# A change to a kernel

A Trainium2 kernel in raw Bass. Each change is traced through the code before it is run; then its result is given, and at the end why.

## The inputs

From the reference program:

~~~python
kernel_name = 'mk_decoder_preln_d1_seqx_r2_4d5424'
~~~

The reference program's inputs, by name, type and shape:

~~~text
x: float32 [4, 1024, 512]
ctx_1024: float32 [4, 64, 512]
L0_attn_W_qkv: float32 [512, 3072]
L0_attn_W_out: float32 [1024, 512]
L0_xattn_Wq: float32 [512, 512]
L0_xattn_Wk: float32 [512, 512]
L0_xattn_Wv: float32 [512, 512]
L0_xattn_Wo: float32 [512, 512]
L0_xattn_bo: float32 [512]
L0_xattn_Wbeta: float32 [16, 512]
L0_xattn_bbeta: float32 [16]
L0_xattn_Walpha: float32 [16, 512]
L0_xattn_balpha: float32 [16]
L0_xattn_gq: float32 [32]
L0_xattn_bq: float32 [32]
L0_xattn_gk: float32 [32]
L0_xattn_bk: float32 [32]
L0_ffn_router_w: float32 [512, 8]
L0_ffn_router_b: float32 [8]
L0_ffn_we_gate: float32 [8, 512, 512]
L0_ffn_we_up: float32 [8, 512, 512]
L0_ffn_we_down: float32 [8, 512, 512]
~~~

## The kernel

This version passes the check below. Parts that the changes do not touch are left out, as marked.

~~~python
from contextlib import ExitStack
import concourse.bass as bass
from concourse import mybir
import numpy as np
F32 = mybir.dt.float32
F32R = mybir.dt.float32r
BF16 = mybir.dt.bfloat16
I32 = mybir.dt.int32
U32 = mybir.dt.uint32
ALU = mybir.AluOpType
ACT = mybir.ActivationFunctionType
AXX = mybir.AxisListType.X
P = 128
B, T, D = 4, 1024, 512
TOK = B * T
NT = TOK // P
ET = D // P
H, HD = 16, 64
SCALE = HD ** -0.5
assert SCALE == 0.125
GH = 4
G = H // GH
QT = T // P
GW = 3 * GH * HD
WCOLS = ET * GW
XH, XD = 16, 32
TC = 64
CT = B * TC // P
NE = 8
BLK = 256
REG = TOK + BLK
NBLK = (2 * TOK) // BLK + NE - 1
NTAB = NBLK + 3
EPS = 1e-5
EPS_NORM = 1e-12
HW = D + 4
# ... lines 37 to 39 left out
def program(nc, io):
    dram = {}
    def scratch(name, shape, dt):
        dram[name] = nc.dram_tensor("scr_" + name, shape, dt).ap()
        return dram[name]
    scratch("xnT", (B, D, T), F32)
    scratch("kc", (B * TC, D), F32)
    scratch("vc", (B * TC, D), F32)
    scratch("ba", (2 * XH, B * TC), F32)
    scratch("mem", (B, XH, XD, XD), F32)
    scratch("attT", (NT, P, 8 * P), F32)
    scratch("rinv", (B * QT, 2, 8 * P), F32)
    scratch("hs", (NE * REG + BLK, HW), F32)
    with ExitStack() as keep:
        early = {
            "xT": keep.enter_context(nc.sbuf_tensor("early_xT", [P, 2, ET, T], F32R)),
            "wq": keep.enter_context(nc.sbuf_tensor("early_wq", [P, 2, ET, 2 * P], F32R)),
            "wv": keep.enter_context(nc.sbuf_tensor("early_wv", [P, 2, ET, GH * HD], F32R)),
            "stage": keep.enter_context(nc.sbuf_tensor("early_stage", [P, 3, ET * D], F32)),
# ... lines 59 to 64 stand in the diff
                "v2": first.enter_context(nc.sbuf_tensor("scan_v", [P, TC, XD // 2], F32)),
                "ab": first.enter_context(nc.sbuf_tensor("scan_ab", [P, 2, TC], F32)),
# ... lines 67 to 82 stand in the diff
    def __enter__(self):
        return self
    def __exit__(self, *a):
        self.ctx.__exit__(*a)
        if a[0] is None:
            self.nc.clear_and_free_semaphores(self.sems)
            self.nc.all_engine_barrier()
    def sb(self, name, shape, dt=F32):
        return self.ctx.enter_context(self.nc.sbuf_tensor(self.name + name, shape, dt))
    def ps(self, name, shape, dt=F32):
        return self.ctx.enter_context(self.nc.psum_tensor(self.name + name, shape, dt))
    def sem(self, name):
        self.sems.append(self.nc.alloc_semaphore(self.name + name))
        return self.sems[-1]
def wait_alone(eng, sem, value, counter):
    eng.wait_ge(sem, value)
    eng.sem_inc(counter, 1)
class Chain:
    def __init__(self, eng, sem, base=0, counter=None):
        self.eng, self.sem, self.base, self.n, self.counter = eng, sem, base, 0, counter
# ... lines 103 to 106 left out
    def sync(self):
        if self.counter is None:
            self.eng.wait_ge(self.sem, self.base + self.n)
        else:
            wait_alone(self.eng, self.sem, self.base + self.n, self.counter)
# ... lines 112 to 114 left out
def context_phase(nc, io, dram, scan, early):
    with Room(nc, "c_") as rm:
        xT, wq, wv, ident = early["xT"], early["wq"], early["wv"], early["ident"]
        cos, sin = early["stage"][:, 1, 0:T], early["stage"][:, 1, T:2 * T]
        keys = scan["keys"][:, :].rearrange("p (c d) -> p c d", c=CT)
# ... lines 120 to 128 left out
        ctx = rm.sb("ctx", [P, CT, D])
# ... lines 130 to 144 left out
        s_x = [rm.sem(f"x{i}") for i in range(QT)]
        s_raw = [rm.sem(f"raw{i}") for i in range(2)]
        s_whi = rm.sem("whi")
        s_wlo = rm.sem("wlo")
        s_bn = rm.sem("bn")
        s_mv = rm.sem("mv")
        s_sd = rm.sem("sd")
        s_rstd = rm.sem("rstd")
        s_xn = rm.sem("xn")
        s_xt = rm.sem("xt")
# ... lines 155 to 157 left out
        s_ctx = rm.sem("ctx")
# ... lines 159 to 162 left out
        s_tab = rm.sem("tab")
# ... lines 164 to 177 left out
        block = rm.ctx.enter_context(nc.Block())
        @block.sync
        def _(sp):
            def load_x(t):
                sp.dma_start(xt[:, t, :], io["x"][t * P:(t + 1) * P, :]).then_inc(s_x[t], 16)
            def weights(dst, src, sem):
                sp.dma_start(dst[:, :, :], io[src].rearrange("(e p) n -> p e n", p=P)).then_inc(sem, 16)
            load_x(0)
            sp.dma_start(ident[:, :], io["ident"]).then_inc(s_id, 16)
            load_x(1)
            sp.dma_start(ctx[:, :, :], io["ctx"].rearrange("(t p) d -> p t d", p=P)).then_inc(s_ctx, 16)
            load_x(2)
            weights(wvc, "wvT", s_wvc)
            load_x(3)
            weights(wg, "wgT", s_wg)
            sp.dma_start(gb[:, :], io["gbias"].partition_broadcast(P)).then_inc(s_wg, 16)
            load_x(4)
            weights(wk, "wkT", s_wk)
            for t in range(5, QT):
                load_x(t)
            sp.dma_start(cos, io["cos"]).then_inc(s_cs, 16)
            sp.dma_start(sin, io["sin"]).then_inc(s_cs, 16)
            for c in range(CT):
                sp.wait_ge(s_v, c + 1)
                sp.dma_start(dram["vc"][c * P:(c + 1) * P, :], vn[:, c, :]).then_inc(s_out, 16)
            sp.wait_ge(s_gc, CT)
            sp.dma_start(dram["ba"][:, :], gT[:, :]).then_inc(s_out, 16)
            sp.wait_ge(s_out, 16 * (CT + 1))
        @block.gpsimd
        def _(gp):
            gp.memset(eps[:, :], EPS).then_inc(s_eps, 1)
            gp.memset(scl[0:64, :], SCALE).then_inc(s_eps, 1)
            gp.wait_ge(s_eps, 2)
            gp.memset(scl[64:P, :], 1.0).then_inc(s_eps, 1)
            gp.wait_ge(s_ctx, 16)
            gp.dma_start(raw[:, 0, :], io["wqk"][0]).then_inc(s_raw[0], 16)
            gp.dma_start(raw[:, 1, :], io["wv"][0]).then_inc(s_raw[1], 16)
            for i, w in enumerate((wq, wv)):
                gp.wait_ge(s_whi, i + 1)
                gp.tensor_tensor(w[:, 1, :, :].rearrange("p e n -> p (e n)"), raw[:, i, :],
                                 w[:, 0, :, :].rearrange("p e n -> p (e n)").bitcast(F32),
                                 ALU.subtract).then_inc(s_wlo, 1)
        @block.scalar
        def _(act):
# ... lines 222 to 272 left out
        def _(pe):
            def turn_x(t):
# ... lines 275 to 280 left out
                mm.then_inc(s_xt, 1)
# ... lines 282 to 329 left out
        @block.vector
        def _(dve):
            ch = Chain(dve, s_dve)
            def stats(t):
                dve.wait_ge(s_x[t], 16)
                dve.bn_stats(bst[:, :], xt[:, t, :]).then_inc(s_bn, 1)
                dve.wait_ge(s_bn, t + 1)
                dve.bn_aggr(mv[:, t % 2, :], bst[:, :]).then_inc(s_mv, 1)
                dve.wait_ge(s_mv, t + 1)
            def normalise(t):
                dve.wait_ge(s_sd, t + 1)
                dve.reciprocal(rstd[:, t % 2:t % 2 + 1], sd[:, t % 2:t % 2 + 1]).then_inc(s_rstd, 1)
                dve.wait_ge(s_rstd, t + 1)
                if t >= 2:
                    dve.wait_ge(s_xt, t - 1)
                dve.tensor_scalar(xn[:, t % 2, :], xt[:, t, :], mv[:, t % 2, 0:1],
                                  rstd[:, t % 2:t % 2 + 1], ALU.subtract, ALU.mult).then_inc(s_xn, 1)
            def low(t):
                dve.wait_ge(s_xhi, t + 1)
                cols = slice(t * P, (t + 1) * P)
                dve.tensor_tensor(xT[:, 1, :, cols], pX[t % 2][:, :].rearrange("p (e t) -> p e t", e=ET),
                                  xT[:, 0, :, cols].bitcast(F32), ALU.subtract).then_inc(s_xlo, 1)
            stats(0)
            for t in range(QT):
                if t + 1 < QT:
                    stats(t + 1)
                normalise(t)
                if t:
                    low(t - 1)
                if t == 4:
                    for c in range(CT):
                        dve.wait_ge(s_G, c + 1)
                        dve.tensor_tensor(gt[:, c, :], (pG, pV[1])[c][:, 0:2 * XH], gb[:, :], ALU.add).then_inc(s_g1, 1)
            for c in range(CT):
                dve.wait_ge(s_g2, c + 1)
# ... lines 365 to 372 stand in the diff
        cos, sin = stage[:, 1, 0:T], stage[:, 1, T:2 * T]
        tmp = stage[:, 2, :].rearrange("p (c r n) -> p c r n", c=2, r=2)
        part = rm.sb("part", [P, 2, 512])
        xt = rm.sb("xt", [P, 2, ET, P])
        bst = rm.sb("bst", [P, 6])
        mv = rm.sb("mv", [P, 2])
        nw = rm.sb("nw", [P, 5])
        rot = early["rot"]
# ... lines 381 to 391 left out
        ident = early["ident"]
        mask = rm.sb("mask", [P, T], BF16)
        M, sp1 = (scan["keys"][:, k * D:(k + 1) * D].rearrange("p (i j) -> p i j", j=XD) for k in range(2))
        coef = rm.sb("coef", [P, XD // 2])
        keys, sq = scan["keys"], xt[:, :, :, :].rearrange("p a e t -> p (a e t)")
# ... lines 397 to 399 left out
        S = [rm.ps(f"S{i}", [P, T // (1 + i)]) for i in range(2)]
        PT = [rm.ps(f"PT{i}", [P, 512]) for i in range(2)]
        O = rm.ps("O", [P, 512])
        Z = [rm.ps(f"Z{i}", [P, 512]) for i in range(2)]
        s_const = rm.sem("const")
        s_key = rm.sem("key")
        s_kvar = rm.sem("kvar")
        s_ksd = rm.sem("ksd")
        s_kn = rm.sem("kn")
        s_kst = rm.sem("kst")
        s_k2 = rm.sem("k2")
        s_pool = rm.sem("pool")
        s_sc = rm.sem("sc")
        s_mem = rm.sem("mem")
        s_load = [rm.sem(f"load{i}") for i in range(2)]
        s_xload = [rm.sem(f"xload{i}") for i in range(2)]
        s_high = rm.sem("high")
        s_wlow = rm.sem("wlow")
        s_xlow = rm.sem("xlow")
        s_zfull = rm.sem("zfull")
        s_zfree = rm.sem("zfree")
        s_rm = rm.sem("rm")
        s_radd = rm.sem("radd")
        s_rhi = rm.sem("rhi")
        s_rot = rm.sem("rot")
        s_vhi = rm.sem("vhi")
        s_stack = [rm.sem(f"stack{i}") for i in range(2)]
        s_sfull = rm.sem("sfull")
        s_nb = rm.sem("nb")
        s_exp = rm.sem("exp")
# ... lines 430 to 435 left out
        s_ofree = rm.sem("ofree")
        s_ost = [rm.sem(f"ost{i}") for i in range(4)]
        s_rst = rm.sem("rst")
        s_sumT = rm.sem("sumT")
        s_sums = rm.sem("sums")
        s_wm = [rm.sem(f"wm{k}") for k in range(6)]
        s_wmhi = rm.sem("wmhi")
        s_wmlo = rm.sem("wmlo")
# ... lines 444 to 446 left out
        s_flo = rm.sem("flo")
        s_scan = rm.sem("scan")
        s_x = [rm.sem(f"x{i}") for i in range(2)]
        s_bn = rm.sem("bn")
        s_mv = rm.sem("mv")
        s_rstd = rm.sem("rstd")
        s_xn = rm.sem("xn")
        s_xt = rm.sem("xt")
        s_xs = rm.sem("xs")
        s_xst = [rm.sem(f"xst{i}") for i in range(2)]
        NG = B * G
        U = NG * GH * QT
        GU = GH * QT
        NPAIR = U // 2
# ... lines 461 to 576 left out
                return xT[:, 0, e, cols], xT[:, 1, e, cols]
            w = wq if p[0] == "wq" else wv
            return (w[:, 0, :, :].rearrange("p e n -> p (e n)"), w[:, 1, :, :].rearrange("p e n -> p (e n)"))
        def x_rows(z):
            return (z[1] // (G * GH // 2)) if z[0] == "q" else z[1] // G
        def x_piece(p):
# ... lines 583 to 591 stand in the diff
                i, sl = hg // 2, hg % 2
                if hg >= 2:
                    sp.wait_ge(s_sfull, QT * (hg - 1))
                for r in range(4):
                    if r == 0:
                        sp.wait_ge(s_rhi, 4 * (i + 1))
                    if r == 2:
                        sp.wait_ge(s_rot, 4 * (i + 1))
# ... lines 600 to 606 left out
            def store(k):
# ... lines 608 to 610 left out
                sp.wait_ge(s_ofree, k + 1)
                sp.dma_start(dram["attT"][t:t + 2, o * HD:(o + 1) * HD, f * P:(f + 1) * P]
                             .rearrange("a d t -> d a t"),
                             ot[:, k % 4, :].rearrange("d (a t) -> d a t", a=2)).then_inc(s_ost[k % 4], 16)
            def store_sums(b):
                sp.wait_ge(s_sums, b + 1)
                sp.dma_start(dram["rinv"][b * QT:(b + 1) * QT, :, :].rearrange("q a (f p) -> (q a f) p", p=P),
                             rT[:, :]).then_inc(s_rst, 16)
            def fetch_tile(m):
                if m >= 2:
                    sp.wait_ge(s_xst[m % 2], 32 * (m // 2))
                if m >= QT and m % QT < 2:
                    sp.wait_ge(s_xlow, xcount[("x", m // QT, 0)])
                sp.dma_start(xt[:, m % 2, :, :].rearrange("p e t -> p (e t)"), io["x"][T + m * P:T + (m + 1) * P, :]).then_inc(s_x[m % 2], 16)
            def store_tile(m, a):
                b, t = m // QT + 1, m % QT
                sp.wait_ge(s_xs, 2 * m + a + 1)
                sp.dma_start(dram["xnT"][b:b + 1, a * 2 * P:(a + 1) * 2 * P, t * P:(t + 1) * P]
                             .rearrange("o (e p) t -> p (o e) t", p=P), xt[:, m % 2, 2 * a:2 * a + 2, :]).then_inc(s_xst[m % 2], 16)
            def load_piece(b):
                for i in range(2):
                    sp.wait_ge(s_xst[i], 16 * QT * b)
                sp.dma_start(source(("x", b, 0)), x_piece(("x", b, 0))).then_inc(s_xload[0], 16)
            for half in range(2):
                for b in range(B):
# ... lines 636 to 639 left out
                    sp.dma_start(scan["v2"][dst, :, :], v[:, half]).then_inc(s_scan, 16)
                    for a in range(2):
                        sp.dma_start(scan["ab"][dst, a, :], dram["ba"][a * XH:(a + 1) * XH, rows]
                                     ).then_inc(s_scan, 16)
            stack(0)
            stack(1)
            sp.wait_ge(s_kn, 1)
            sp.dma_start(dram["kc"].rearrange("(c p) d -> p c d", p=P),
                         keys[:, :].rearrange("p (c d) -> p c d", c=CT)).then_inc(s_kst, 16)
            fetch_tile(0)
            sp.wait_ge(s_kst, 16)
            for half in range(2):
                for b in range(B):
                    p0 = half * B * XH + b * XH
                    sp.dma_start(scan["k2"][p0:p0 + XH, :, :],
                                 dram["kc"][b * TC:(b + 1) * TC, :].rearrange("t (h j) -> h t j", h=XH)
                                 ).then_inc(s_k2, 16)
            def load_front(j):
                i = NG * GH // 2 - 1
                if j == 0:
                    for k in range(2):
                        sp.wait_ge(s_xst[k], 16 * QT * (B - 1))
                    for k in range(4):
                        sp.wait_ge(s_ost[k], 16 * NPAIR // B // 4)
                    sp.wait_ge(s_rst, 16)
                    sp.wait_ge(s_zfull, zi[("q", i, 3)] + 1)
                else:
                    sp.wait_ge(s_radd, 4 * (i + 1))
                sp.dma_start(front_rows(j), dram["attT"][j:j + 1, :, :].rearrange("o p (f t) -> p (o f) t", t=P)
                             ).then_inc(s_first[j], 16)
                for a in range(2):
                    sp.dma_start(front_sums(j)[a * 64:(a + 1) * 64, :],
                                 dram["rinv"][j, a:a + 1, :].rearrange("a n -> (a n)").partition_broadcast(64)
                                 ).then_inc(s_first[j], 16)
            for u in range(U + 6):
                if u == U + 3:
                    store_sums(B - 1)
# ... lines 677 to 686 left out
                for a in range(2):
                    if tile_in(u, 11 + 4 * a) is not None:
                        store_tile(tile_in(u, 11 + 4 * a), a)
                if u % (GU * G) == GU * (G - 1) and u // (GU * G) + 1 < B:
                    load_piece(u // (GU * G) + 1)
            sp.wait_ge(s_rst, 16 * B)
            for i in range(4):
# ... lines 694 to 701 stand in the diff
                    gp.wait_ge(s_xst[i], 16 * QT * p[1])
                return x_piece(p)
            def load_x(b):
                gp.wait_ge(s_rot, 4 * (b * G * GH // 2 - 1) + 2)
                gp.dma_start(source(("x", b, 3)), x_rows_of(("x", b, 3))).then_inc(s_xload[1], 16)
            def load(k):
                p = by_raw[k]
                if k >= 2:
                    q = by_raw[k - 2]
                    if q[0] == "x":
                        gp.wait_ge(s_xlow, xcount[q])
                    else:
                        gp.wait_ge(s_wlow, wcount[q])
                if p[0] == "x":
                    src = x_rows_of(p)
                elif p[0] == "wq":
                    src = io["wqk"][pair_of(p[1])]
                else:
                    src = io["wv"][p[1] % G]
                gp.dma_start(source(p), src).then_inc(s_load[k % 2], 16)
            def low(p):
                if p[0] != "x":
                    hi, lo = target(p)
                    gp.wait_ge(s_high, pidx[p] + 1)
                    gp.tensor_tensor(lo, source(p), hi.bitcast(F32), ALU.subtract).then_inc(s_wlow, 1)
# ... lines 727 to 734 left out
            gp.wait_ge(s_pool, 1)
            gp.affine_select(out=mask[:, T - P:T], in_=mask[:, T - P:T], compare_op=ALU.is_ge, fill=MASKED,
                             base=0, pattern=[[-1, P]], channel_multiplier=1).then_inc(s_pool, 1)
            def rope_add(i, c):
                gp.wait_ge(s_zfree, zi[("q", i, 2 * c + 1)] + 1)
                gp.tensor_tensor(tmp[:, c, 0, :], tmp[:, c, 0, :], part[:, 0, :], ALU.subtract).then_inc(s_radd, 1)
                gp.tensor_tensor(tmp[:, c, 1, :], tmp[:, c, 1, :], part[:, 1, :], ALU.add).then_inc(s_radd, 1)
            def rope_low(i, c):
                cols = slice(c * 512, (c + 1) * 512)
                for r in range(2):
                    gp.wait_ge(s_rhi, 4 * i + 2 * c + r + 1)
                    gp.tensor_tensor(rot[:, 2 + r, cols], tmp[:, c, r, :], rot[:, r, cols].bitcast(F32),
                                     ALU.subtract).then_inc(s_rot, 1)
            rs = Chain(gp, s_rstd)
            rs.step(gp.memset(nw[:, 4:5], -0.5))
            def norm_tile(m):
                gp.wait_ge(s_mv, m + 1)
# ... lines 752 to 757 left out
                gp.tensor_scalar(xt[:, m % 2, :, :], xt[:, m % 2, :, :], mv[:, 0:1], nw[:, 3:4], ALU.subtract,
                                 ALU.mult).then_inc(s_xn, 1)
# ... lines 760 to 766 left out
            def load_next():
                last = NG * GH // 2 - 1
                gp.wait_ge(s_zfree, zi[("q", last, 3)] + 1)
                gp.wait_ge(s_rot, 4 * (last + 1))
                gp.wait_ge(s_wlow, len(wcount))
                for sl in range(2):
                    gp.wait_ge(s_stack[sl], 192 * (last + 1))
                for k in range(6):
                    gp.dma_start(stage[:, k // 2, k % 2 * T:(k % 2 + 1) * T],
                                 io["wmem"][k // 3][:, k % 3 * T:(k % 3 + 1) * T]).then_inc(s_wm[k], 16)
            def context_start():
                gp.wait_ge(s_scan, 16 * 24)
                gp.wait_ge(s_k2, 16 * 8)
# ... lines 780 to 802 left out
            def tail_low(k):
                gp.wait_ge(s_wmhi, k + 1)
                gp.tensor_tensor(xT[:, 1, k, :], tail(k), xT[:, 0, k, :].bitcast(F32),
                                 ALU.subtract).then_inc(s_wmlo, 1)
            def at_turn(u):
                return u // GU % G == G - 1 and u // (GU * G) + 1 < B and u % GU < QT
            for u in range(U + 2):
# ... lines 810 to 820 left out
                if b < B and w == 6:
# ... lines 822 to 836 left out
                    context_row(ROWS_AT.index(u))
                if u == ROWS_AT[-1] + 2:
                    for a in range(2):
                        gp.dma_start(dram["mem"][:, :, a * half:(a + 1) * half, :].rearrange("b h i j -> (b h) (i j)"),
                                     M[a * 64:(a + 1) * 64, :, :].rearrange("p i j -> p (i j)")).then_inc(s_mem, 16)
            gp.wait_ge(s_mem, 32)
# ... lines 843 to 850 stand in the diff
                return pe.matmul(out, lhs(1), rhs(0), start=False, stop=stop)
            def z_ready(z):
                if zi[z] >= 2:
                    pe.wait_ge(s_zfree, zi[z] - 1)
                if z[0] in ("q", "v"):
                    w = ("wq" if z[0] == "q" else "wv", z[1])
                    if w in wcount:
                        pe.wait_ge(s_wlow, wcount[w])
            def x_ready(z, e):
                x = ("x", x_rows(z), z[2] // 2 * 2 + e // 2)
                if x in xcount and z[2] % 2 == 0 and e % 2 == 0:
                    pe.wait_ge(s_xlow, xcount[x])
# ... lines 863 to 884 left out
            def scores(u):
# ... lines 886 to 889 left out
                if u >= 2:
                    pe.wait_ge(s_exp, u - 1)
# ... lines 892 to 898 left out
                mm.then_inc(s_sfull, 1)
            def turn(u):
                qt = tile_of(u)
                k = pt_index(u)
                pe.wait_ge(s_exp, u + 1)
# ... lines 904 to 912 left out
            def values(k):
# ... lines 914 to 916 left out
                if k:
                    pe.wait_ge(s_ofree, k)
# ... lines 919 to 933 left out
            def turn_tile(u, m, a):
                if m + a:
                    pe.wait_ge(s_xs, 2 * m + a)
                pe.wait_ge(s_xn, m + 1)
                if values_done(u):
                    pe.wait_ge(s_ofree, values_done(u))
# ... lines 940 to 942 left out
                mm.then_inc(s_xt, 1)
            def values_at(u, k):
                for a in range(2):
                    for lag in range(1, 4):
                        if tile_in(u, 9 + 4 * a + lag) is not None:
                            pe.wait_ge(s_xs, 2 * tile_in(u, 9 + 4 * a + lag) + a + 1)
                for lag in range(1, 4):
                    if sums_turn(u - lag) is not None:
                        pe.wait_ge(s_sums, sums_turn(u - lag) + 1)
                values(k)
            def turn_sums(b, out):
                pe.wait_ge(s_exp, GU * G * (b + 1))
# ... lines 955 to 974 left out
            for u in range(U + 6):
# ... lines 976 to 979 left out
                if u == U + 2:
                    last = U // QT * PER - 1
                    pe.wait_ge(s_ptlo, last - (last - LATE) % 4 + 1)
                    turn_sums(B - 1, Z[0][:, 0:P])
                fill(u, 0)
                if sums_turn(u) is not None:
                    pe.wait_ge(s_ofree, values_done(u))
                    turn_sums(sums_turn(u), O[:, 2 * P:3 * P])
                for a in range(2):
                    if tile_in(u, 9 + 4 * a) is not None:
                        turn_tile(u, tile_in(u, 9 + 4 * a), a)
                if 2 <= u < U + 2:
                    turn(u - 2)
# ... lines 993 to 1000 stand in the diff
                if p in ridx:
                    act.wait_ge(s_load[ridx[p] % 2], 16 * (ridx[p] // 2 + 1))
                else:
                    act.wait_ge(s_xload[p[2] // 3], 16 * p[1])
                if p[0] == "x" and p[1]:
                    act.wait_ge(s_zfull, zi[("q", p[1] * G * GH // 2 - 1, p[2] // 2 * 2 + 1)] + 1)
# ... lines 1007 to 1010 left out
                act.activation(hi, source(p), ACT.Copy).then_inc(s_high, 1)
            def rope_high(i, c):
                act.wait_ge(s_radd, 4 * i + 2 * c + 2)
# ... lines 1014 to 1016 left out
                for r in range(2):
                    act.activation(rot[:, r, c * 512:(c + 1) * 512], tmp[:, c, r, :],
                                   ACT.Copy).then_inc(s_rhi, 1)
            def v_high(n, j):
# ... lines 1021 to 1023 left out
                act.activation(v2[:, n % 2, 2 * j:2 * j + 2, :, 0, :],
                               zbank(("v", n, j))[:, :].rearrange("p (t h d) -> p t h d", t=2, h=GH),
                               ACT.Copy).then_inc(s_vhi, 1)
            def exps(u):
                act.wait_ge(s_nb, u + 1)
# ... lines 1029 to 1033 left out
                act.activation(pb[u % 2][:, 0:cols], S[u % 2][:, slice(*score_columns(u))], ACT.Exp,
                               bias=nmax[:, u % GU:u % GU + 1], scale=-1.0,
                               accum_out=rsum[:, b % 2, col:col + 1]).then_inc(s_exp, 1)
# ... lines 1037 to 1049 left out
            def key_root(k):
                act.wait_ge(s_kvar, k + 1)
                act.activation(kst[1], kst[0], ACT.Sqrt).then_inc(s_ksd, 1)
            def tail_high(k):
                act.wait_ge(s_wm[k], 16)
# ... lines 1055 to 1069 left out
            for u in range(U + 6):
# ... lines 1071 to 1077 left out
                        high(p)
                for i, c in rope_turn(u):
                    rope_high(i, c)
                for n, j in ends(v_steps(u - 1), 8):
                    v_high(n, j)
                if u in TAIL_HIGH:
# ... lines 1084 to 1091 stand in the diff
            def per_head(x):
                return x.unsqueeze(2).broadcast_to([P, CH, XD])
            def per_dim(x):
                return x.unsqueeze(1).broadcast_to([P, CH, XD])
            def key_variance():
                ch.step(dve.tensor_reduce(kst[0], heads(keys[:, :]), AXX, ALU.add))
# ... lines 1098 to 1101 left out
                dve.tensor_scalar(kst[0], kst[0], 1.0 / XD, EPS, ALU.mult, ALU.add).then_inc(s_kvar, 1)
            def key_norm():
                dve.wait_ge(s_ksd, 1)
                ch.step(dve.reciprocal(kst[2], kst[1]))
                ch.step(dve.tensor_tensor(heads(keys[:, :]), heads(keys[:, :]), per_head(kst[2]), ALU.mult))
            def key_affine():
                dve.wait_ge(s_const, 32)
                ch.step(dve.tensor_tensor(heads(keys[:, :]), heads(keys[:, :]), per_dim(gk), ALU.mult))
                ch.step(dve.tensor_tensor(heads(keys[:, :]), heads(keys[:, :]), per_dim(bk), ALU.add))
            def key_length():
                ch.step(dve.tensor_tensor(sq, keys[:, :], keys[:, :], ALU.mult))
                dve.tensor_reduce(kst[0], heads(sq), AXX, ALU.add).then_inc(s_kvar, 1)
            def key_unit():
                dve.wait_ge(s_ksd, 2)
                ch.step(dve.tensor_scalar(kst[2], kst[1], EPS_NORM, None, ALU.max))
                ch.step(dve.reciprocal(kst[3], kst[2]))
                dve.tensor_tensor(heads(keys[:, :]), heads(keys[:, :]), per_head(kst[3]), ALU.mult
                                  ).then_inc(s_kn, 1)
            def x_low(p):
                k = pidx[p]
                hi, lo = target(p)
                dve.wait_ge(s_high, k + 1)
                dve.tensor_tensor(lo, source(p), hi.bitcast(F32), ALU.subtract).then_inc(s_xlow, 1)
            def rope_mult(i, j):
# ... lines 1126 to 1130 left out
                if i:
                    dve.wait_ge(s_rot, 4 * i - 2 + 2 * c)
                if a and i + c:
                    dve.wait_ge(s_radd, 4 * i + 2 * c)
                out = (tmp[:, c, 0, :], tmp[:, c, 1, :]) if a == 0 else (part[:, 0, :], part[:, 1, :])
                dve.tensor_tensor(out[0], zbank(z)[:, :], first[:, cols], ALU.mult).then_inc(s_rm, 1)
                dve.tensor_tensor(out[1], zbank(z)[:, :], second[:, cols], ALU.mult).then_inc(s_zfree, 1)
            def tile_stats(m):
                dve.wait_ge(s_x[m % 2], 16 * (m // 2 + 1))
                dve.bn_stats(bst[:, :], xt[:, m % 2, :, :].rearrange("p e t -> p (e t)")).then_inc(s_bn, 1)
                dve.wait_ge(s_bn, m + 1)
                if m:
                    dve.wait_ge(s_xn, m)
                dve.bn_aggr(mv[:, :], bst[:, :]).then_inc(s_mv, 1)
            def tile_out(m, a):
                dve.wait_ge(s_xt, 2 * m + a + 1)
                dve.tensor_copy(xt[:, m % 2, 2 * a:2 * a + 2, :].rearrange("p e t -> p (e t)"),
                                O[:, 2 * P:4 * P]).then_inc(s_xs, 1)
            def v_low(n, j):
                dve.wait_ge(s_vhi, 4 * n + j + 1)
# ... lines 1151 to 1154 left out
            def rowmax(u):
                cols = (tile_of(u) + 1) * P
                dve.wait_ge(s_sfull, u + 1)
                sc = S[u % 2][:, slice(*score_columns(u))]
                dve.tensor_tensor_reduce(out=sc, in0=sc, in1=mask[:, T - cols:T], scale=-1.0, scalar=-MASKED,
                                         op0=ALU.add, op1=ALU.min,
                                         accum_out=nmax[:, u % GU:u % GU + 1]).then_inc(s_nb, 1)
# ... lines 1162 to 1171 left out
            def sums(b):
                dve.wait_ge(s_sumT, b + 1)
                if b:
                    dve.wait_ge(s_rst, 16 * b)
                turned = O[:, 2 * P:3 * P] if b + 1 < B else Z[0][:, 0:P]
                dve.reciprocal(rT[:, :], turned).then_inc(s_sums, 1)
            def out_add(k):
# ... lines 1179 to 1183 left out
                if k >= 4:
                    dve.wait_ge(s_ost[k % 4], 16 * (k // 4))
                dve.tensor_tensor(ot[:, k % 4, :].rearrange("d (a t) -> d a t", a=2),
                                  O[0:HD, :].rearrange("d (a t) -> d a t", a=4)[:, 0:4:3, :],
                                  otmp[:, :].rearrange("d (a t) -> d a t", a=2), ALU.add).then_inc(s_ofree, 1)
            def front_low(j):
                dve.wait_ge(s_fhi, j + 1)
                dve.tensor_tensor(front[:, j, 1, :, :], front_rows(j), front[:, j, 0, :, :].bitcast(F32),
                                  ALU.subtract).then_inc(s_flo, 1)
# ... lines 1193 to 1203 left out
            for u in range(U + 6):
# ... lines 1205 to 1207 left out
                if u == 0:
                    dve.wait_ge(s_pool, 2)
# ... lines 1210 to 1218 left out
                if u == U + 2:
                    sums(B - 1)
# ... lines 1221 to 1228 left out
                for i, j in ends(q_steps(u - 1), 4):
                    if j == 3:
                        rope_mult(i, j)
                if sums_turn(u) is not None:
                    sums(sums_turn(u))
                for a in range(2):
                    if tile_in(u, 9 + 4 * a) is not None:
# ... lines 1236 to 1241 stand in the diff
    def sb(self, name, shape, dt=F32):
        return self.room.sb(self.name + name, shape, dt)
    def ps(self, name, shape, dt=F32):
# ... lines 1245 to 1280 stand in the diff
    return early["wq" if a == 0 else "wv"][:, :, :, :].rearrange("p k e n -> p (k e n)")
def pad(eng, dram, route, zero, e):
    z = eng.value_load(route["tab"][0:1, 3, e:e + 1], min_val=0, max_val=(NE - 1) * REG + TOK)
    return eng.dma_start(dram["hs"][bass.ds(z, BLK), :].rearrange("(a p) d -> p a d", p=P), zero[:, :, :])
def memory_phase(rm, nc, io, dram, route, early):
    mw = rm.sb("mw", [P, 2, ET, D], F32R)
# ... lines 1287 to 1290 left out
    ap = early["rot"][:, :, :].rearrange("p (j a) (f t) -> p j a f t", j=2, t=P)
# ... lines 1292 to 1301 left out
    hn = rm.sb("hn", [P, 4, HW])
# ... lines 1303 to 1309 left out
    ident = route["ident"]
    zero = route["zero"]
# ... lines 1312 to 1316 left out
    it = rm.sb("it", [P, NTAB], I32)
    itok = rm.sb("itok", [P, 4], I32)
# ... lines 1319 to 1372 left out
    whi, wlo, raw = route["whi"], route["wlo"], route["raw"]
# ... lines 1374 to 1385 left out
    def sweep(eng, step, steps=NT + LAG):
# ... lines 1387 to 1399 left out
    def wait_turn(eng, r, kind, j):
        at, _ = nth(turns, r, 3, kind, j)
# ... lines 1402 to 1419 left out
    def sync(sp):
# ... lines 1421 to 1434 left out
        def load_x(r, j):
            t = r * QT + j
            wait_alone(sp, s["x2"], t - 1 + CR, s["any"])
            sp.dma_start(x[:, j % 2, :], io["x"][bass.ds(t * P, P), :]).then_inc(s[f"xl{j % 2}"], 16)
        def step(r, i):
# ... lines 1440 to 1446 left out
            if here(r, i - 2):
                t = r * QT + i - 2
                wait_alone(sp, s["x3"], t + 1 + CR, s["any"])
                sp.dma_start(io["out"][bass.ds(t * P, P), :], x3[:, i % 2, :]).then_inc(s[f"st3{i % 2}"], 16)
# ... lines 1451 to 1463 left out
        for i in range(2):
            sp.wait_ge(s[f"st3{i}"], 16 * (B * QT // 2 + 1))
        sp.dma_start(dram["hs"][NE * REG:NE * REG + BLK, :].rearrange("(a p) d -> p a d", p=P),
                     zero[:, :, :]).then_inc(s["zero"], 16)
        sp.wait_ge(s["fin"], 1)
        pad(sp, dram, route, zero, 0).then_inc(s["zero"], 16)
        sp.wait_ge(s["zero"], 32)
    def pool(gp):
        pool = Chain(gp, s["pool"])
        pool.do(gp.memset(bd[:, :, :], 0.0))
        pool.do(gp.memset(zero[:, :, :], 0.0))
# ... lines 1475 to 1478 left out
        pool.do(gp.iota(it[:, :], pattern=[[1, NTAB]], base=0, channel_multiplier=0))
# ... lines 1480 to 1482 left out
        pool.do(gp.affine_select(out=lower[:, :, :], in_=lower[:, :, :], compare_op=ALU.is_ge, fill=0.0,
                                 base=0, pattern=[[1, NE], [-1, NE]], channel_multiplier=0))
        pool.do(gp.affine_select(out=tri[:, :], in_=tri[:, :], compare_op=ALU.is_ge, fill=0.0,
                                 base=-1, pattern=[[1, P]], channel_multiplier=-1))
        pool.step(gp.tensor_copy(itf[:, :], it[:, :]))
        pool.step(gp.tensor_copy(tok[:, :], itok[:, :]))
        pool.do(gp.tensor_scalar(zero[:, :, C_TOK:C_TOK + 1], tok[:, 0:BLK // P].unsqueeze(2),
                                 float(TOK + 4 * P), None, ALU.add))
        pool.do(gp.tensor_copy(iota8[:, :], itf[:, 0:NE]))
        pool.do(gp.tensor_scalar(thr[:, 1:], itf[:, 1:TOK // BLK], float(BLK), None, ALU.mult))
# ... lines 1493 to 1499 left out
        def step(r, i):
            t = r * QT + i
            if here(r, i - 4) and after(r, i - 4, 2):
                gp.wait_ge(s[f"sc{(i - 6) % 4}"], 32 * (r * QT // 4 + (i - 6) // 4 + 1))
                gp.sem_inc(s["scd"], 1)
            if here(r, i):
# ... lines 1506 to 1511 stand in the diff
            if here(r, i + 2) and after(r, i + 2, 3):
                att_scale(r, i + 2)
            if isinstance(r, int) and t == 2:
                gp.wait_ge(s["wl"], 2)
                for k in range(3):
                    gp.dma_start(route["raw"][:, k, :], io["we"][0, k]).then_inc(s["pre"], 16)
            if here(r, i - 4):
# ... lines 1519 to 1530 left out
                for k in range(2):
                    gp.indirect_dma_start(dram["hs"][:, :],
# ... lines 1533 to 1742 left out
    def vector(dve):
# ... lines 1744 to 1907 left out
        dve.tensor_copy(hn[:, :, D:HW], tok[:, :].unsqueeze(2).broadcast_to([P, 4, HW - D])).then_inc(s["side"], 1)
# ... lines 1909 to 1929 left out
        dve.tensor_copy(route["tab"][:, 3, 0:NE], fill[:, :]).then_inc(s["fin"], 1)
# ... lines 1931 to 1938 left out
        E, before, t0, t1 = (tb[:, k, :] for k in range(4))
        ch.step(dve.tensor_tensor(past[:, :, :], itf[:, :].unsqueeze(2).broadcast_to([P, NTAB, NE]),
                                  end[:, :].unsqueeze(1).broadcast_to([P, NTAB, NE]), ALU.is_ge))
        ch.step(dve.tensor_reduce(E, past[:, :, :], AXX, ALU.add))
        ch.step(dve.tensor_tensor(past[:, :, :], past[:, :, :],
                                  nb[:, :].unsqueeze(1).broadcast_to([P, NTAB, NE]), ALU.mult))
        ch.do(dve.tensor_scalar(t1, E, NE - 0.5, None, ALU.is_lt))
        ch.do(dve.tensor_scalar(route["expert"][:, :], E, NE - 1.0, None, ALU.min))
        ch.step(dve.tensor_reduce(before, past[:, :, :], AXX, ALU.add))
        ch.step(dve.tensor_tensor(before, itf[:, :], before, ALU.subtract))
        ch.step(dve.scalar_tensor_tensor(out=before, in0=before, scalar=float(BLK), in1=t1,
# ... lines 1950 to 1952 left out
        dve.tensor_copy(route["tab"][:, 1, :], t0).then_inc(route["tabbed"], 1)
    return sync, pool, tensor, scalar, vector
def expert_phase(rm, nc, io, dram, route):
    WM = ET * D
    RT = BLK // P
    raw = route["raw"]
    rows = route["hn"][:, 0:RT, :]
# ... lines 1960 to 1964 left out
    dest = rm.sb("dest", [P, RT], I32)
    hT, aT = (route["mw"][:, k, :, :].rearrange("p e n -> p (e n)").rearrange("p (a f r) -> p a f r", a=2, f=ET)
              for k in range(2))
    sil, a32 = route["x2b"][:, 0:2, :], route["x2b"][:, 2:4, :]
    y = route["x2"]
    ident = route["ident"]
    part = rm.sb("part", [P, 1], I32)
    partf = rm.sb("partf", [P, 1])
    same = rm.sb("same", [P, NTAB])
    first = rm.sb("first", [P, NTAB])
    source = rm.sb("source", [P, 3, NTAB], I32)
    ix = rm.sb("ix", [P, 3], I32)
    pT, pG, pU, pY = route["banks"]
    def w(k, a):
# ... lines 1979 to 1985 stand in the diff
    HALF = WM // 2
    SKIP = 1 << 16
    def sync(sp):
        def load_rows(j):
            r = sp.value_load(route["tab"][0:1, 1, bass.ds(j, 1)], min_val=0, max_val=NE * REG)
            sp.dma_start(rows[:, :, :], dram["hs"][bass.ds(r, BLK), :].rearrange("(t p) d -> p t d", p=P)
                         ).then_inc(s["rows"], 16)
        for k in range(4):
            sp.wait_ge(route["scattered"][k], 32 * NT // 4)
        sp.dma_start(rows[:, :, :], dram["hs"][0:BLK, :].rearrange("(t p) d -> p t d", p=P)
                     ).then_inc(s["rows"], 16)
        for e in range(1, NE):
            pad(sp, dram, route, route["zero"], e).then_inc(s["padded"], 16)
        sp.wait_ge(s["padded"], 16 * (NE - 1))
        sp.wait_ge(route["tabbed"], 1)
        with sp.Fori(0, NBLK - 1) as j:
            wait_alone(sp, s["Th"], 2 * j + 2, s["any"])
            wait_alone(sp, s["nxt"], j + 1, s["any"])
            load_rows(j + 1)
        for t in range(RT):
            sp.wait_ge(s[f"st{t}"], 16 * NBLK)
    def pool(gp):
        gp.iota(part[:, :], pattern=[[0, 1]], base=0, channel_multiplier=1).then_inc(s["part"], 1)
        gp.wait_ge(s["part"], 1)
        gp.tensor_copy(partf[:, :], part[:, :]).then_inc(s["part"], 1)
        gp.wait_ge(s["src"], 6)
        we = io["we"].rearrange("e k p n -> (e k p) n")
        def point(j):
            gp.tensor_copy(ix[:, :].unsqueeze(2), source[:, :, bass.ds(j, 1)]).then_inc(s["ix"], 1)
        def fetch(k):
            gp.indirect_dma_start(raw[:, k, :], None, we, bass.IndirectOffsetOnAxis(ap=ix[:, k:k + 1], axis=0),
                                  bounds_check=NE * 3 * P - 1, oob_is_err=False).then_inc(s[f"raw{k}"], 16)
        def add_rows(t):
            gp.indirect_dma_start(io["out"][:, :],
                                  bass.IndirectOffsetOnAxis(ap=dest[:, t:t + 1], axis=0),
                                  y[:, t, :], None, compute_op=ALU.add).then_inc(s[f"st{t}"], 16)
        point(1)
        gp.wait_ge(s["ix"], 1)
        for k in range(2):
            wait_alone(gp, s[f"wlo{k}"], 2, s["any"])
            fetch(k)
        with gp.Fori(0, NBLK - 1) as j:
            wait_alone(gp, s["wlo2"], 2 * j + 2, s["any"])
            fetch(2)
            for k in range(3):
                wait_alone(gp, s[f"raw{k}"], 16 * j + 16, s["any"])
            point(j + 2)
            wait_alone(gp, s["ix"], j + 2, s["any"])
            wait_alone(gp, s["wlo0"], 2 * j + 4, s["any"])
            fetch(0)
            wait_alone(gp, s["y"], 2 * j + 1 + CR, s["any"])
            add_rows(0)
            wait_alone(gp, s["y"], 2 * j + 2 + CR, s["any"])
            add_rows(1)
            wait_alone(gp, s["wlo1"], 2 * j + 4, s["any"])
            fetch(1)
            for t in range(RT):
                gp.wait_ge(s[f"st{t}"], 16 * j + 16)
            gp.sem_inc(s["added"], 1)
        for k in range(2):
            gp.wait_ge(s[f"raw{k}"], 16 * NBLK)
        for t in range(RT):
            gp.wait_ge(s["y"], 2 * (NBLK - 1) + t + 1 + CR)
            add_rows(t)
    def tensor(pe):
# ... lines 2051 to 2060 left out
        def product(j, k, out, h, sem):
            if h == 0:
                pe.wait_ge(s[f"wlo{k}"], 2 * j + 2)
# ... lines 2064 to 2179 left out
        ch.step(dve.tensor_tensor(same[:, 1:NTAB], route["expert"][:, 1:NTAB], route["expert"][:, 0:NTAB - 1],
                                  ALU.is_equal))
        ch.step(dve.tensor_scalar(first[:, :], route["expert"][:, :], float(3 * P), None, ALU.mult))
# ... lines 2183 to 2232 left out
def kernel(**inputs):
# ... lines 2234 to 2239 left out
    def two(w, i):
# ... lines 2241 to 2263 left out
    io = {n[3:]: nc.dram_tensor(n, x.shape, mybir.dt.from_np(x.dtype), kind="ExternalInput").ap()
          for n, x in arrays.items()}
    io["out"] = nc.dram_tensor("out", (TOK + BLK, D), F32, kind="ExternalOutput").ap()
# ... lines 2267 to 2269 left out
~~~

## The check

Each version is built for the chip and then run in the instruction-level simulator with its race detector on. The run must end, and the outputs must be finite and agree with the reference within bounds. A version can fail by a data race, a semaphore race, a deadlock, NaN or inf, wrong values, a read of memory that it has not written, or a refusal by the build. The simulator fills memory that was never written with NaN and refuses most reads of bytes that still belong to an earlier tile. The race detector takes semaphore waits and drains, with what follows from them, as order. Queue order serves between TensorE's matmuls and transposes, except in the row-tile case below; on another engine it does not order a compute instruction's write after an earlier compute instruction's read, whatever the distance. It also counts as data races, when nothing orders them, two engines on one PSUM bank and 32-partition quadrant, reads included; two matmuls from different row tiles of one tiling mode into one bank and quadrant; and two Pool instructions in which different Q7 cores both read or both write the same 16 partitions, the cores being counted from each operand's start partition. A wait on an engine's compute instruction covers its earlier compute instructions. Most reads of SBUF or PSUM bytes last written under another tensor's name are refused, padding included.

## Change 1, to the kernel above

~~~diff
--- before.py
+++ after.py
@@ -59,6 +59,7 @@
             "ident": keep.enter_context(nc.sbuf_tensor("early_ident", [P, P], F32)),
             "rot": keep.enter_context(nc.sbuf_tensor("early_rot", [P, 4, T], F32R)),
         }
+        rm = keep.enter_context(Room(nc, ""))
         with ExitStack() as first:
             scan = {
                 "k2": first.enter_context(nc.sbuf_tensor("scan_k", [P, TC, XD], F32)),
@@ -67,16 +68,16 @@
                 "keys": first.enter_context(nc.sbuf_tensor("scan_keys", [P, CT * D], F32)),
             }
             context_phase(nc, io, dram, scan, early)
-            attention_phase(nc, io, dram, scan, early)
+            attention = attention_phase(rm, io, dram, scan, early)
         route = {
-            "expert": keep.enter_context(nc.sbuf_tensor("expert", [P, NTAB], F32)),
-            "tab": keep.enter_context(nc.sbuf_tensor("tab", [P, 4, NTAB], I32)),
+            "expert": rm.ctx.enter_context(nc.sbuf_tensor("expert", [P, NTAB], F32)),
+            "tab": rm.ctx.enter_context(nc.sbuf_tensor("tab", [P, 4, NTAB], I32)),
             "raw": early["stage"],
             "ident": early["ident"],
-            "zero": keep.enter_context(nc.sbuf_tensor("zero", [P, BLK // P, HW], F32)),
+            "zero": rm.ctx.enter_context(nc.sbuf_tensor("zero", [P, BLK // P, HW], F32)),
             "early": early,
         }
-        last_phases(nc, io, dram, route, early)
+        last_phases(rm, nc, io, dram, route, early, attention)
 class Room:
     def __init__(self, nc, name):
         self.nc, self.name, self.ctx, self.sems = nc, name, ExitStack(), []
@@ -365,8 +366,21 @@
                 ch.step(dve.tensor_scalar(gt2[:, c, :], gt2[:, c, :], 1.0, None, ALU.add))
                 dve.reciprocal(gt[:, c, :], gt2[:, c, :]).then_inc(s_g3, 1)
             low(QT - 1)
-def attention_phase(nc, io, dram, scan, early):
-    with Room(nc, "a_") as rm:
+class Stage:
+    def __init__(self, room, name):
+        self.room, self.name, self.ctx = room, name, ExitStack()
+    def __enter__(self):
+        return self
+    def __exit__(self, *a):
+        self.ctx.__exit__(*a)
+    def sb(self, name, shape, dt=F32):
+        return self.ctx.enter_context(self.room.nc.sbuf_tensor(self.name + name, shape, dt))
+    def ps(self, name, shape, dt=F32):
+        return self.ctx.enter_context(self.room.nc.psum_tensor(self.name + name, shape, dt))
+    def sem(self, name):
+        return self.room.sem(self.name + name)
+def attention_phase(room, io, dram, scan, early):
+    with Stage(room, "a_") as rm:
         wq, wv, xT = early["wq"], early["wv"], early["xT"]
         stage = early["stage"]
         raw = stage[:, 0, :].rearrange("p (a n) -> p a n", a=2)
@@ -583,9 +597,19 @@
             c, e = p[2] // 2, p[2] % 2
             return (dram["xnT"][p[1]:p[1] + 1, e * 2 * P:(e + 1) * 2 * P, c * 512:(c + 1) * 512]
                     .rearrange("o (e p) t -> p (o e) t", p=P))
-        block = rm.ctx.enter_context(nc.Block())
-        @block.sync
-        def _(sp):
+        def handed_over(eng, stores):
+            eng.wait_ge(s_ofree, NPAIR)
+            eng.wait_ge(s_flo, 2)
+            eng.wait_ge(s_wmlo, 4)
+            eng.wait_ge(s_sums, B)
+            if stores:
+                eng.wait_ge(s_rst, 16 * B)
+                for i in range(4):
+                    eng.wait_ge(s_ost[i], 16 * NPAIR // 4)
+                eng.wait_ge(s_mem, 32)
+                for k in (4, 5):
+                    eng.wait_ge(s_wm[k], 16)
+        def sync(sp):
             sp.dma_start(gk, io["gk"].partition_broadcast(P)).then_inc(s_const, 16)
             sp.dma_start(bk, io["bk"].partition_broadcast(P)).then_inc(s_const, 16)
             def stack(hg):
@@ -694,8 +718,8 @@
                 sp.wait_ge(s_ost[i], 16 * NPAIR // 4)
             for i in range(2):
                 sp.wait_ge(s_xst[i], 16 * QT * (B - 1))
-        @block.gpsimd
-        def _(gp):
+            handed_over(sp, True)
+        def pool(gp):
             gp.memset(mask[:, :], 0.0).then_inc(s_pool, 1)
             def x_rows_of(p):
                 for i in range(2):
@@ -843,8 +867,8 @@
             for k in range(6):
                 gp.wait_ge(s_wm[k], 16)
             gp.wait_ge(s_wmlo, 4)
-        @block.tensor
-        def _(pe):
+            handed_over(gp, True)
+        def tensor(pe):
             def split_mm(out, lhs, rhs, start, stop):
                 pe.matmul(out, lhs(0), rhs(0), start=start, stop=False)
                 pe.matmul(out, lhs(0), rhs(1), start=False, stop=False)
@@ -993,8 +1017,8 @@
                 fill(u, 1)
                 if values_turn(u) is not None and values_turn(u) % 2 == 0:
                     values_at(u, values_turn(u))
-        @block.scalar
-        def _(act):
+            handed_over(pe, False)
+        def scalar(act):
             def high(p):
                 k = pidx[p]
                 hi, lo = target(p)
@@ -1084,8 +1108,8 @@
                     tail_high(TAIL_HIGH.index(u))
                 if u in (U + 1, U + 2):
                     front_high(u - U - 1)
-        @block.vector
-        def _(dve):
+            handed_over(act, True)
+        def vector(dve):
             ch = Chain(dve, s_key)
             def heads(x):
                 return x.rearrange("p (h j) -> p h j", j=XD)
@@ -1236,6 +1260,10 @@
                         tile_out(tile_in(u, 9 + 4 * a), a)
                 if u in (U + 2, U + 3):
                     front_low(u - U - 2)
+            handed_over(dve, True)
+        spare = [s_const, s_key, s_kvar, s_ksd, s_kn, s_kst, s_k2, s_scan, s_pool, s_bn, s_mv, s_rstd, s_xn, s_xt, s_xs,
+                 *s_xst, *s_x, *s_load, *s_xload, s_xlow, s_wlow, s_high, s_rm, s_radd, s_rhi, s_rot]
+        return sync, pool, tensor, scalar, vector, spare
 class Part:
     def __init__(self, room, name):
         self.room, self.name = room, name
@@ -1245,36 +1273,41 @@
         return self.room.ps(self.name + name, shape, dt)
     def sem(self, name):
         return self.room.sem(self.name + name)
-def last_phases(nc, io, dram, route, early):
-    with Room(nc, "") as rm:
-        for k in ("whi", "wlo"):
-            route[k] = [rm.sem(f"e_{k}{i}") for i in range(3)]
-        for k in ("pre", "tabbed", "zeroed"):
-            route[k] = rm.sem(f"r_{k}")
-        route["scattered"] = [rm.sem(f"r_sc{i}") for i in range(4)]
-        one = memory_phase(Part(rm, "m_"), nc, io, dram, route, early)
-        two = expert_phase(Part(rm, "e_"), nc, io, dram, route)
-        block = rm.ctx.enter_context(nc.Block())
-        @block.sync
-        def _(sp):
-            one[0](sp)
-            two[0](sp)
-        @block.gpsimd
-        def _(gp):
-            one[1](gp)
-            two[1](gp)
-        @block.tensor
-        def _(pe):
-            one[2](pe)
-            two[2](pe)
-        @block.scalar
-        def _(act):
-            one[3](act)
-            two[3](act)
-        @block.vector
-        def _(dve):
-            one[4](dve)
-            two[4](dve)
+def last_phases(rm, nc, io, dram, route, early, attention):
+    for k in ("whi", "wlo"):
+        route[k] = [rm.sem(f"e_{k}{i}") for i in range(3)]
+    for k in ("pre", "tabbed", "zeroed"):
+        route[k] = rm.sem(f"r_{k}")
+    route["scattered"] = [rm.sem(f"r_sc{i}") for i in range(4)]
+    route["spare"] = attention[5]
+    one = memory_phase(Part(rm, "m_"), nc, io, dram, route, early)
+    two = expert_phase(Part(rm, "e_"), nc, io, dram, route)
+    block = rm.ctx.enter_context(nc.Block())
+    @block.sync
+    def _(sp):
+        attention[0](sp)
+        one[0](sp)
+        two[0](sp)
+    @block.gpsimd
+    def _(gp):
+        attention[1](gp)
+        one[1](gp)
+        two[1](gp)
+    @block.tensor
+    def _(pe):
+        attention[2](pe)
+        one[2](pe)
+        two[2](pe)
+    @block.scalar
+    def _(act):
+        attention[3](act)
+        one[3](act)
+        two[3](act)
+    @block.vector
+    def _(dve):
+        attention[4](dve)
+        one[4](dve)
+        two[4](dve)
 def expert_weights(early, k, a):
     if k < 2:
         return early["xT"][:, k, 2 * a:2 * a + 2, :].rearrange("p e t -> p (e t)")
@@ -1506,6 +1539,9 @@
                 if isinstance(r, int) and t == 0:
                     gp.wait_ge(s["c"], 16 * 6)
                 gp.wait_ge(s["x2"], t + 1 + CR)
+                if t == QT:
+                    for sem in route["spare"]:
+                        gp.sem_clear(sem)
                 if after(r, i, 4):
                     gp.wait_ge(s["x3"], t - 3 + CR)
                 gp.tensor_tensor(x2b[:, i % 4, :], x2[:, i % 2, :], bo[:, :], ALU.add).then_inc(s["x2b"], 1)
@@ -1979,7 +2015,8 @@
         return expert_weights(route["early"], k, a)
     names = ("any padded rows raw0 raw1 raw2 Th thi tlo ahi alo G U sil mul "
              "Y y st0 st1 added nxt side arg gate wt part src ix").split()
-    s = {k: rm.sem(k) for k in names}
+    s = dict(zip(names, route["spare"]))
+    assert len(s) == len(names)
     for k in range(3):
         s[f"whi{k}"], s[f"wlo{k}"] = route["whi"][k], route["wlo"][k]
     CR = 2
~~~

### Trace

1. Hunks in order.
- `program` opens `Room(nc, "")` before `first`. Attention gets it, and `expert`, `tab` and `zero` are entered on its `ctx`.
- A `Stage` class frees tensors at exit but leaves its semaphores in the room.
- `nc.Block()` of attention becomes five functions. Each ends with `handed_over`, whose argument is False only for TensorE.
- `spare` lists old attention semaphores.
- `last_phases` runs attention, memory and expert in one block.
- The memory phase's Pool step clears `route["spare"]` when `t == QT`.
- The expert phase takes its semaphores from `spare`.

2. Does the assertion hold? The first string has any, padded, rows, raw0-2, Th, thi, tlo, ahi, alo, G, U, sil, mul: 15. The second has Y, y, st0, st1, added, nxt, side, arg, gate, wt, part, src, ix: 13. The total is 28. `spare` has 9 up to `s_pool`, 15 up to `s_xs`, 23 after the four pairs, and 30 with `s_xlow, s_wlow, s_high, s_rm, s_radd, s_rhi, s_rot`. `zip` stops at 28, so `len(s) == len(names)`. The last two, `s_rhi` and `s_rot`, are cleared and unused. No semaphore serves two names.

3. Is the tensor nesting legal? The room enters `keep` before `first`. The tensors put on `rm.ctx` come after `first` has closed, and the Stage closes its own context inside `first`. Allocation order is therefore last in, first out, and the addresses match the old layout. At the end `Room.__exit__` closes the block before `clear_and_free_semaphores`. The Stage stays open only while the closures are defined, but they run later with addresses already assigned. Their instructions thus use bytes now also named by memory tensors, and order must come from semaphores.

4. `attention_phase` no longer has `nc` as a parameter. The printed body uses `rm.sb`, `rm.ps` and `rm.sem`, and its one `nc.Block()` is removed. The left-out lines cannot be judged.

5. Is PSUM safe without the barrier? TensorE waits for `s_ofree >= NPAIR`, `s_flo >= 2`, `s_wmlo >= 4` and `s_sums >= B`. The final sums read `Z[0]` on VectorE, and `s_sums` covers that. Reads of S by `rowmax` and `exps` precede `turn(u)`, which waits `s_exp, u + 1`, and the last values feed the last `s_ofree`. `tile_out` reads O earlier on VectorE than the final `s_ofree`, so a wait on that covers it. TensorE writes only PSUM, so lacking the store waits does not expose SBUF.

6. Is SBUF safe for the engines that write it?
- `ot` is read by stores: `s_ost[i] >= 16 * NPAIR // 4` for all four.
- `rT`: `s_rst >= 16 * B`.
- M: `s_mem >= 32`.
- Stage pieces 4 and 5 have explicit waits. The earlier pieces pass through `tail_high` and `tail_low` into `s_wmlo`.
- `xt` has no direct `s_xst` wait in `handed_over`. For 24 tiles, each parity has 12 tiles times two stores, or 384. `load_front(0)` waits `16 * QT * (B - 1)`, which is 384, before the front loads. Those loads lead to the high parts and `s_flo`, so every engine inherits it.
- Pool's reads of `k2`, `v2` and `keys` precede its last `tail_low`, and Pool waits `s_wmlo >= 4`.

VectorE waits for its own final `s_ofree` and `s_flo`, so a later write is ordered after its earlier reads.

7. DRAM reads of `attT`, `rinv` and `mem` in the next phase come after the same full counts. The DMA notes of the Trainium skill (DMA: Bandwidth & Descriptors) say only the full increment shows the data has landed; 16 per transfer is what is counted here. `handed_over` takes final totals, so no partial sum passes for them.

8. Can the clear hit a live attention wait? Pool clears after `wait_ge(s["x2"], t + 1 + CR)` with t=8. Tile 8's x2 needs SyncE's load of x tile 8, issued after SyncE's attention code, and x2 products and their evacuation by compute engines that have also passed their attention code. The printed `load_x` supports the SyncE part; the exact ScalarE link is left out. DMA increments of the list have final waits: `s_const` 32 on VectorE, `s_k2` 128 and `s_scan` 384 on Pool, `s_xload` on ScalarE at `16 * p[1]`, and `s_xst` on SyncE. All are before the hand-over.

9. Can an expert increment precede the clear? Pool issues the clears, then increments `x2b` for tile 8. Other engines reach expert code only after all 32 tiles, which consume Pool's x2b. SyncE reaches expert code after `wait_ge(s["fin"], 1)`. Before that point the memory phase has its own dictionary. First trip: `rows` rises from 0 to 16. The middle and last counts, such as `st0` at `16 * NBLK`, also need a zero start.

10. Is the clear emitted at all? The neighbouring lines guard with `isinstance(r, int) and t == 0`, so r may be a loop register. The new `if t == QT` has no guard. If r=1 is a Python integer, i=0 gives t=8 and one clear. If r is a register in that round, an equality that is plainly false would leave, say, `any` at 32 and `rows` at a nonzero value, and the expert waits would pass early. `sweep` (lines 1387 on) is left out, so the branch is open, and it is the largest risk.

11. Is there a deadlock at the hand-over? Every total is produced by attention code issued before the `handed_over` of its producer: ofree, flo and sums by VectorE, wmlo by Pool, ost and rst by SyncE, mem and wm by Pool. No producer waits for another's hand-over.

12. Do the semaphores fit? The printed attention list gives about sixty plus those in left-out lines. They now coexist with the memory phase's semaphores, while 28 expert ones vanish. Nothing printed points past the limit.

13. Weighing. Counts, memory hand-over and lifetimes close in the printed code. The riskiest new access is the reuse of cleared semaphores; the x2 wait before the clear and the x2b increment after it close its order, provided the unseen sweep makes t equal QT as an integer. Were the clear absent, the first failure would be stale counts, seen as a race. The forecast leans to a pass.

Verdict before the run: it passes the check (chance of passing: 66 in 100).

### Result

The version deadlocked.

~~~text
DeadlockException: Deadlock detected!
simulate(): machine quiescent with 9 timeline(s) still parked — deadlock:
  The program has branches, so an instruction said to be still to come may never run.
  Core 0: PL is stuck at I-5550 (DMACopy, kernel.py:1568): it waits for descriptor-ring space: Sem113 is 0 and must be >= 48.
  Core 0: PE is stuck at I-20662 (Matmult, kernel.py:1623): m_mwl (Sem189) is 14 and must be >= 15. DVE I-33928 (TensorTensor, kernel.py:1902) would add 1, but comes 13 instructions after I-33906, where DVE is stuck; 3 more instructions would add to it.
  Core 0: DVE is stuck at I-33906 (EventSemaphore, just before kernel.py:1812): m_scd (Sem230) is 23 and must be >= 24. PL I-5555 (EventSemaphore, just before kernel.py:1547) would add 1, but comes 3 instructions after I-5550, where PL is stuck; 10 more instructions would add to it.
  Core 0: SP is stuck at I-2460 (EventSemaphore, just before kernel.py:1463): m_ahi (Sem195) is 29 and must be >= 30. ACT I-26946 (Activation, kernel.py:1693) would add 1, but comes 1 instruction after I-26945, where ACT is stuck; 4 more instructions would add to it.
  Core 0: ACT is stuck at I-26945 (EventSemaphore, just before kernel.py:1693): m_an (Sem194) is 25 and must be >= 26. PL I-5560 (TensorTensor, kernel.py:1531) would add 1, but comes 6 instructions after I-5550, where PL is stuck; 4 more instructions would add to it.
~~~

## Trying a fix

Pool, at kernel.py:1568, likely a scatter into `dram["hs"]`, waits for descriptor-ring space until Sem113 is 48; it is 0. The stalls of PE, DVE, SP and ACT likely follow. Ring space is claimed against the completion count of an older Pool DMA. `spare` lists three semaphores of attention's Pool DMAs: both of `s_load`, from `load`, and `s_xload[1]`, whose three loads end at 48. Sem113 is likely one of them. `gp.sem_clear(sem)` at `t == QT` sets it to 0, and nothing raises it again before the scatter. The `spare` list set this off. The repair tried here leaves those counts standing and still supplies 28 semaphores: 30 less 3 is 27, so `s_nb`, raised by VectorE and awaited in `exps`, makes 28. The remaining printed DMA semaphores in the list are SyncE's.

~~~diff
--- before.py
+++ after.py
@@ -1263,5 +1263,5 @@
             handed_over(dve, True)
         spare = [s_const, s_key, s_kvar, s_ksd, s_kn, s_kst, s_k2, s_scan, s_pool, s_bn, s_mv, s_rstd, s_xn, s_xt, s_xs,
-                 *s_xst, *s_x, *s_load, *s_xload, s_xlow, s_wlow, s_high, s_rm, s_radd, s_rhi, s_rot]
+                 *s_xst, *s_x, s_nb, s_xload[0], s_xlow, s_wlow, s_high, s_rm, s_radd, s_rhi, s_rot]
         return sync, pool, tensor, scalar, vector, spare
 class Part:
~~~

The Pool DMA counts now stay at their totals, so a later ring wait on them is met at once. The list holds 15 + 2 + 2 + 1 + 1 + 7 = 28 entries, which meets the assertion exactly and allocates nothing new. Each wait on `s_nb` precedes an `s_exp` increment, which leads to `s_ofree` and the hand-over. The expert phase has not yet run on cleared semaphores, and a Pool DMA in a left-out line could use another listed one. Chance of passing: 77 in 100.

The patched version passed the check.

The run confirms that the deadlock goes once the two `s_load` semaphores and `s_xload[1]` are no longer cleared; the patched version was not run on a chip. It does not show which of the three was Sem113, nor that all three had to go. The patch cures the fault and adds no wait. It gives up the reuse of those three, with `s_nb` in exchange. Skipping them only at `gp.sem_clear(sem)` would not do: `zip` would still give them to the expert phase, which would start on their old counts.

## Why change 1 failed

Before Pool takes ring space again for new descriptors, the simulator must see the older ones there finished, through the semaphore and the count they were issued with. That their transfers have landed does not help once the count is erased. Before the change, attention's `Room` exit cleared its semaphores through `clear_and_free_semaphores`, which likely settles the ring record as well; its body is not printed. Whether a chip would hang is unclear and not run.

The trace in hindsight. Step 8 went wrong. It asked only "Can the clear hit a live attention wait?" and said "DMA increments of the list have final waits". It took a semaphore as free once the kernel's own waits are met, never listed `s_load`, and did not ask which queue raises each one. The printed `gp.dma_start(...)` lines in `load` and `load_x` show Pool as issuer, and Pool issues more DMAs after the clear.

Step 10 ranked an unemitted clear as the largest risk. The count of 0 in the message indicates that the clear ran, and the patched version keeps the same unguarded `if t == QT`. Step 11 rightly found no cycle at the hand-over, but looked no further for a hang. Step 13 repeated the error of step 8: it held that the x2 wait before the clear and the x2b increment after it "close its order", which leaves out the Pool DMAs that had raised the cleared semaphores. The counts of 28 and 30 in step 2 and the 384 in step 6 are right.

To carry over. When a change clears or reuses a semaphore in mid-program, check which queue's DMAs raised it: in this simulator one raised by Pool DMAs may still be needed for descriptor-ring space after every wait that the kernel puts on it has passed.
